# A change to a kernel

A Trainium2 kernel in raw Bass. Each change is traced through the code before it is run; then its result is given, and at the end why.

## The inputs

From the reference program:

~~~python
kernel_name = 'mk_adaln_d2_jaxref_r8_0af8b9'
~~~

The reference program's inputs, by name, type and shape:

~~~text
L0_attn_x: float32 [4, 1024, 128]
L0_attn_qkv_w: float32 [128, 384]
L0_attn_qkv_b: float32 [384]
L0_attn_out_w: float32 [128, 128]
L0_attn_out_b: float32 [128]
L0_attn_proj: float32 [16, 8, 64]
L0_ffn_Wr: float32 [128, 64]
L0_ffn_br: float32 [64]
L0_ffn_Wup: float32 [64, 128, 32]
L0_ffn_bup: float32 [64, 32]
L0_ffn_Wgate: float32 [64, 128, 32]
L0_ffn_bgate: float32 [64, 32]
L0_ffn_Wdown: float32 [64, 32, 128]
L0_ffn_bdown: float32 [64, 128]
L0_c: float32 [4, 128]
L0_wmod: float32 [128, 768]
L1_attn_W_qkv: float32 [384, 128]
L1_attn_W_out: float32 [128, 128]
L1_attn_b_out: float32 [128]
L1_ffn_w_gate: float32 [352, 128]
L1_ffn_w_up: float32 [352, 128]
L1_ffn_w_down: float32 [128, 352]
L1_c: float32 [4, 128]
L1_wmod: float32 [128, 768]
~~~

## The kernel

This version passes the check below. Parts that the changes do not touch are left out, as marked.

~~~python
from contextlib import ExitStack
import concourse.bass as bass
from concourse import mybir
F32 = mybir.dt.float32
F16 = mybir.dt.float16
BF16 = mybir.dt.bfloat16
U32 = mybir.dt.uint32
ALU = mybir.AluOpType
ACT = mybir.ActivationFunctionType
AX = mybir.AxisListType
ds = bass.ds
P = 128
NB = 4
L = 1024
T = NB * L
ST = 512
NC = L // P
WS = 64.0
NH, HD, MF = 16, 8, 64
E, HH = 64, 32
GS, NG = 64, T // 64
BUDGET = NG * 16
EBLK = E * HH // P
FS = 32768.0
LN_EPS = 1e-5
FIRST = 1
I_FF = 352
NBLK = [128, 128, 96]
QW = 6 * P + I_FF
class Chain:
    def __init__(self, eng, sem, turn=None, per=0, first=0):
        self.eng, self.sem, self.turn, self.per, self.n, self.first = eng, sem, turn, per, 0, first
    def __call__(self, ins):
        self.n += 1
        ins.then_inc(self.sem, 1)
        base = 0 if self.turn is None else self.turn * self.per
        self.eng.wait_ge(self.sem, base + self.first + self.n)
    def end(self):
        assert self.turn is None or self.n == self.per, self.n
# ... lines 40 to 47 left out
def fp4_rounding(nc, step, src, n, w):
    sc, rc, xn, m = w["sc"][:, 0:n // 16], w["rc"][:, 0:n // 16], w["xn"][:, 0:n], w["m"][:, 0:n]
    step(nc.vector.tensor_reduce(sc, blocks(src), AX.X, ALU.max, apply_absolute_value=True))
# ... lines 51 to 58 left out
def fp4_quant(nc, step, src, dst, n, w):
    xn = w["xn"][:, 0:n]
# ... lines 61 to 64 left out
def program(nc, x, qkv_w, qkv_b, out_w, out_b, proj, Wr, br, Wup, bup, Wgate, bgate, Wdown, bdown,
# ... lines 66 to 70 left out
    with ctx:
        def sb(name, shape, dt=F32):
            return ctx.enter_context(nc.sbuf_tensor(name, shape, dt))
        def scoped(stage):
            taken = []
            def stand(dma=()):
                for h in taken:
                    nc.sync.sem_inc(h, 16 if h in dma else FIRST)
                nc.all_engine_barrier()
            def clear():
                nums = sorted(h.num for h in taken)
                runs = [n for n in nums if n - 1 not in nums]
                for first in runs:
                    last = next(n for n in nums if n >= first and n + 1 not in nums)
                    nc.gpsimd.sem_clear(range(first, last + 1))
                nc.all_engine_barrier()
            def sem(name):
                taken.append(stage.enter_context(nc.semaphore(name)))
                return taken[-1]
            stage.callback(clear)
            return sem, stand
        bank = [ctx.enter_context(nc.psum_tensor(f"bank{i}", [P, ST], F32)) for i in range(8)]
        XT = sb("XT", [P, T])
        Hhi, Hlo = sb("Hhi", [P, T], F16), sb("Hlo", [P, T], F16)
        ident = sb("ident", [P, P])
        mean_w = sb("mean_w", [P, P])
        centre_w = sb("centre_w", [P, P])
        eps_ln = sb("eps_ln", [P, 1])
        mod = sb("mod", [P, 2, 6, NB])
        ga_bo = sb("ga_bo", [P, 2, NB])
        gb_tile = sb("gb_tile", [P, NB, L // ST])
        Wf = [[sb(f"Wf{i}{j}", [P, NH * MF], F16) for j in "hl"] for i in "qk"]
        Wv = [sb(f"Wv{j}", [P, P], F16) for j in "hl"]
        bf = sb("bf", [P, 8, 2])
        bv = sb("bv", [P, P])
        Wo0 = sb("Wo0", [P, P])
        causal = sb("causal", [P, P])
        Wrs = [sb(f"Wrs{j}", [P, E], F16) for j in "hl"]
        brb = sb("brb", [P, E])
        RS = sb("RS", [P, T // 2])
        keys = sb("keys", [P, T // 2])
        F2 = sb("F2", [P, T], F16)
        Wu = [sb(f"Wu{j}", [P, E * HH], F16) for j in "hl"]
        Wg = [sb(f"Wg{j}", [P, E * HH], F16) for j in "hl"]
        Wd = sb("Wd", [P, EBLK, P])
        bu, bg = sb("bu", [P, EBLK]), sb("bg", [P, EBLK])
        bd = [sb(f"bd{j}", [P, P], F16) for j in "hl"]
        spread = sb("spread", [P, EBLK, P], F16)
        ones16 = sb("ones16", [P, P], F16)
        ones32 = sb("ones32", [P, P])
        W1 = [sb(f"W1{j}", [P, 3 * P], F16) for j in "hl"]
# ... lines 122 to 129 stand in the diff
            wqkT = tb("wqkT", [P, 2 * P])
            projbd = tb("projbd", [P, NH * MF])
            bqk = tb("bqk", [P, 2])
            cT = tb("cT", [P, 2, NB])
            wm = tb("wm", [P, 2, 6 * P])
            bo = tb("bo", [P, 2])
            sgn, mag = tb("sgn", [P, 2, NB]), tb("mag", [P, 2, NB])
            wr_f, bd_f = tb("wr_f", [P, E]), tb("bd_f", [P, P])
            wu_f, wg_f = tb("wu_f", [P, E * HH]), tb("wg_f", [P, E * HH])
            w1_f, wo1_f = tb("w1_f", [P, 3, P]), tb("wo1_f", [P, P])
            wq_n, wq_q = tb("wq_n", [P, QW]), tb("wq_q", [P, QW])
            work = {k: tb("prep_" + k, [P, QW]) for k in ("xn", "m")}
            work |= {k: tb("prep_" + k, [P, QW // 16]) for k in ("sc", "rc")}
# ... lines 143 to 149 stand in the diff
            s_mod = sem("prep_mod")
# ... lines 151 to 163 stand in the diff
                    nc.gpsimd.memset(projbd[:], 0.0).then_inc(s_zero, 1)
                    nc.gpsimd.memset(wq_n[:], 0.0).then_inc(s_zero, 1)
                    pool.wait_ge(s_zero, 2)
                    step(nc.gpsimd.memset(ident[:], 1.0))
                    step(nc.gpsimd.affine_select(out=ident[:], in_=ident[:], compare_op=ALU.is_equal, fill=0.0,
                                                 base=0, pattern=[[-1, P]], channel_multiplier=1))
# ... lines 170 to 172 left out
                    step(nc.gpsimd.memset(mean_w[:], 1.0 / P))
                    step(nc.gpsimd.memset(eps_ln[:], LN_EPS))
                    step(nc.gpsimd.memset(ones16[:], 1.0))
                    step(nc.gpsimd.memset(ones32[:], 1.0))
                    step(nc.gpsimd.memset(spread[:], 1.0))
                    for part in range(2):
                        v = spread[E * part:E * part + E, :, :].rearrange("p k (a c) -> p k a c", c=HH)
# ... lines 180 to 231 stand in the diff
                    for i in range(8):
                        pe.wait_ge(s_x[i], 16)
                        pe.wait_ge(s_xtd[i % 2], i // 2)
                        for c in range(4):
                            t = nc.tensor.transpose(bank[i % 2][:, c * P:(c + 1) * P], xin[:, i, c, :], ident[:])
                        t.then_inc(s_xt[i % 2], 1)
                    pe.wait_ge(s_silu, 1)
                    for l in range(2):
                        for j in range(6):
                            n = (l * 6 + j) * NB
# ... lines 242 to 247 stand in the diff
                    pe.wait_ge(s_wqtd, 1)
                    for i in range(2):
                        for k in range(2):
                            nc.tensor.matmul(bank[4 + 2 * i + k][:, :], wqkT[:, i * P:(i + 1) * P],
                                             projbd[:, k * ST:(k + 1) * ST], start=True, stop=True).then_inc(s_wf, 1)
                    for p in range(8):
# ... lines 254 to 261 stand in the diff
                    pe.wait_ge(s_q4, 1)
                    for k, n in enumerate(NBLK):
                        for i in range(2):
                            nc.tensor.transpose(bank[5 + i][:, k * P:k * P + n],
                                                wq_q[0:n, (3 * i + k) * P:(3 * i + k + 1) * P], ident[0:n, 0:n])
                        t = nc.tensor.transpose(bank[7][0:n, k * P:(k + 1) * P],
# ... lines 268 to 270 left out
                def _(dve):
                    step = Chain(dve, s_dve)
                    dve.wait_ge(s_const, N_CONST)
                    nc.vector.tensor_tensor(centre_w[:], ident[:], mean_w[:], ALU.subtract)
                    dve.wait_ge(s_mod, 1)
                    step(nc.vector.tensor_copy(mod[:].rearrange("p l j b -> p (l j b)"), bank[2][:, 0:12 * NB]))
                    for j in (1, 4):
                        step(nc.vector.tensor_scalar(mod[:, :, j, :], mod[:, :, j, :], 1.0, None, ALU.add))
                    for j in (2, 5):
                        step(nc.vector.tensor_scalar(sgn[:], mod[:, :, j, :], 0.0, 2.0, ALU.is_ge, ALU.mult))
                        step(nc.vector.scalar_tensor_tensor(mag[:], mod[:, :, j, :], -1.0, mod[:, :, j, :], ALU.mult, ALU.max))
                        step(nc.vector.tensor_scalar(mag[:], mag[:], 0.25, None, ALU.max))
                        step(nc.vector.scalar_tensor_tensor(mod[:, :, j, :], sgn[:], 1.0, mag[:], ALU.subtract, ALU.mult))
                    for l in range(2):
                        step(nc.vector.tensor_scalar(ga_bo[:, l, :], mod[:, l, 2, :], bo[:, l:l + 1], None, ALU.mult))
                    step(nc.vector.tensor_copy(gb_tile[:], mod[:, 1, 5, :].unsqueeze(2).to_broadcast([P, NB, L // ST])))
# ... lines 287 to 289 left out
                    for i in range(2):
                        for k in range(2):
                            hi, lo = (Wf[i][j][:, k * ST:(k + 1) * ST] for j in range(2))
                            step(nc.vector.tensor_scalar(hi, bank[4 + 2 * i + k][:, :], WS, None, ALU.mult))
                            step(nc.vector.scalar_tensor_tensor(lo, bank[4 + 2 * i + k][:, :], WS, hi, ALU.mult,
                                                                ALU.subtract))
                    nc.vector.tensor_scalar(bf[:].rearrange("p a b -> p (a b)"), bank[3][:, 0:16], WS, None,
                                            ALU.mult).then_inc(s_wfd, 1)
                    def split(hi, lo, src):
# ... lines 299 to 386 stand in the diff
        while size <= SORTED_RUN:
            m = size // 2
            SORT_LOCAL.append((size, m > 1))
            while m > 1:
                SORT_LOCAL.append((m, False))
                m //= 2
            size *= 2
        def compare_exchange(dst, src, size, flip):
            a = src.rearrange("p (n k) -> p n k", k=size)
            o = dst.rearrange("p (n k) -> p n k", k=size)
# ... lines 397 to 402 left out
        class Router:
            def __init__(self, tag, tmp, sem, ps_c, ps_v):
                def tb(name, shape):
                    return [tmp.enter_context(nc.sbuf_tensor(f"{tag}_{name}{j}", shape, F32)) for j in range(2)]
                self.sq, self.xn, self.rs = (tb(n, [P, ST]) for n in ("sq", "xn", "rs"))
                self.hf = self.sq
                self.pr = tb("pr", [P, 4, E])
                self.mx, self.sm, self.rc = (tb(n, [P, 4]) for n in ("mx", "sm", "rc"))
                self.ps_c, self.ps_v = ps_c, ps_v
                self.s = {n: sem(f"{tag}_{n}") for n in (
# ... lines 413 to 416 left out
            def centre(self, pe, a, u, j):
                nc.tensor.matmul(self.ps_c[j][:, :], centre_w[:], XT[:, ds(a * L + j * ST, ST)], start=True,
                                 stop=True).then_inc(self.s["cen"], 1)
            def variance(self, pe, u, j):
                pe.wait_ge(*self.done(u, j, "sq"))
                nc.tensor.matmul(self.ps_v[j][:, :], mean_w[:], self.sq[j][:], start=True,
                                 stop=True).then_inc(self.s["var"], 1)
            def logits(self, pe, a, u, j):
                pe.wait_ge(*self.done(u, j, "ln"))
                pe.wait_ge(*self.done(u, j, "lo"))
# ... lines 427 to 436 left out
            def square(self, act, u, j):
                act.wait_ge(*self.done(u, j, "cen"))
                nc.scalar.activation(self.sq[j][:], self.ps_c[j][:, :], ACT.Square).then_inc(self.s["sq"], 1)
            def inverse_root(self, act, u):
                for j in range(2):
                    act.wait_ge(*self.done(u, j, "var"))
                    nc.scalar.activation(self.rs[j][:], self.ps_v[j][:, :], ACT.Ln,
                                         bias=eps_ln[:]).then_inc(self.s["ln"], 1)
                for j in range(2):
                    act.wait_ge(*self.done(u, j, "ln"))
                    nc.scalar.activation(self.rs[j][:], self.rs[j][:], ACT.Exp, scale=-0.5).then_inc(self.s["rs"], 1)
            def h_high(self, act, a, u, j):
                act.wait_ge(*self.done(u, j, "xn"))
                act.nop(nofuse=True)
                nc.scalar.activation(Hhi[:, ds(a * L + j * ST, ST)], self.xn[j][:], ACT.Identity,
                                     bias=mod[:, 0, 3, ds(a, 1)],
                                     scale=mod[:, 0, 4, ds(a, 1)]).then_inc(self.s["hi"], 1)
            def exponent(self, act, u, j):
                act.wait_ge(*self.done(u, j, "lg"))
                nc.scalar.activation(self.pr[j][:], self.pr[j][:], ACT.Exp).then_inc(self.s["ex"], 1)
            def take_centred(self, dve, u, j):
                dve.wait_ge(self.s["sort"], FIRST + u * len(SORT_LOCAL))
                dve.wait_ge(*self.done(u, j, "sq"))
                nc.vector.tensor_copy(self.xn[j][:], self.ps_c[j][:, :]).then_inc(self.s["xc"], 1)
            def normalise(self, dve, a, u, j):
                dve.wait_ge(*self.done(u, j, "xc"))
                dve.wait_ge(*self.done(u, j, "rs"))
                nc.vector.tensor_tensor(self.xn[j][:], self.xn[j][:], self.rs[j][:], ALU.mult).then_inc(self.s["xn"], 1)
                dve.wait_ge(*self.done(u, j, "xn"))
                nc.vector.tensor_scalar(self.hf[j][:], self.xn[j][:], mod[:, 0, 4, ds(a, 1)], mod[:, 0, 3, ds(a, 1)],
                                        ALU.mult, ALU.add).then_inc(self.s["h"], 1)
            def h_low(self, dve, a, u, j):
                own = ds(a * L + j * ST, ST)
                dve.wait_ge(*self.done(u, j, "hi"))
                dve.wait_ge(*self.done(u, j, "h"))
                nc.vector.tensor_tensor(Hlo[:, own], self.hf[j][:], Hhi[:, own], ALU.subtract).then_inc(self.s["lo"], 1)
            def less_maximum(self, dve, u, j):
# ... lines 474 to 480 left out
                nc.vector.tensor_tensor(lg[:], lg[:], self.mx[j][:].unsqueeze(2).to_broadcast([P, 4, E]),
                                        ALU.subtract).then_inc(self.s["lg"], 1)
# ... lines 483 to 494 left out
            def sort(self, dve, a, u, first, last):
                own = ds(a * SORTED_RUN, SORTED_RUN)
                for i in range(first, last):
# ... lines 498 to 501 left out
                    src = RS[:, own] if i == 0 else self.xn[(i + 1) % 2][:]
                    dst = keys[:, own] if i == len(SORT_LOCAL) - 1 else self.xn[i % 2][:]
                    compare_exchange(dst, src, *SORT_LOCAL[i]).then_inc(self.s["sort"], 1)
        def causal_attention():
            with ExitStack() as tmp:
                sem, stand = scoped(tmp)
                def tb(name, shape):
                    return tmp.enter_context(nc.sbuf_tensor("att_" + name, shape, F32))
# ... lines 510 to 519 left out
                cT = tb("cT", [P, ST])
# ... lines 521 to 528 left out
                rt = Router("att_rt", tmp, sem, (psO, psS), psF)
# ... lines 530 to 534 left out
                with nc.Block() as block:
                    @block.gpsimd
                    def _(pool):
                        step = Chain(pool, s["preset"], first=FIRST)
                        step(nc.gpsimd.memset(qblk[64:128, :, 0, :], 0.0))
                        step(nc.gpsimd.memset(qblk[0:64, :, 1, :], 0.0))
                        step(nc.gpsimd.memset(v1[:], 0.0))
                        step(nc.gpsimd.memset(v1[:, :, :, :, HD:HD + 1], 1.0))
                    @block.tensor
                    def _(pe):
                        pe.wait_ge(s["preset"], FIRST + 4)
                        def batch(b, a):
# ... lines 547 to 560 left out
                            def out_proj(sc):
                                take_psM()
                                nc.tensor.matmul(psM[:, :], Wo0[:], cT[:], start=True, stop=True).then_inc(s["Y"], 1)
                                free[0] = (s["yd"], b * 2 + sc + 1)
                            for c in range(NC):
                                sc, cc = c // 4, c % 4
                                own = slice(cc * P, cc * P + P)
                                if cc == 0:
                                    cols = ds(b * L + sc * ST, ST)
                                    for p in range(8):
# ... lines 571 to 586 left out
                                        split_mm(nc, psQ[p % 2][:, :], Wf[0][0][:, w], Wf[0][1][:, w], Hhi[:, cols],
                                                 Hlo[:, cols]).then_inc(s["f"], 1)
                                        if p > 1:
                                            pe.wait_ge(s["ka"], FIRST + n - 1)
                                        split_mm(nc, psK[p % 2][:, :], Wf[1][0][:, w], Wf[1][1][:, w], Hhi[:, cols],
                                                 Hlo[:, cols]).then_inc(s["f"], 1)
# ... lines 593 to 682 left out
                    def _(act):
                        def batch(b, a):
# ... lines 685 to 687 left out
                            def gated(sc):
# ... lines 689 to 691 left out
                                nc.scalar.activation(yt[:], psM[:, :], ACT.Identity, bias=ga_bo[:, 0, ds(b, 1)],
                                                     scale=mod[:, 0, 2, ds(b, 1)]).then_inc(s["yd"], 1)
                            for c in range(NC):
                                sc = c // 4
                                if c % 4 == 0:
                                    for p in range(8):
                                        n = b * 32 + sc * 16 + 2 * p
                                        act.wait_ge(s["f"], FIRST + n + 1)
                                        nc.scalar.activation(qblk[0:64, p, 0, :], psQ[p % 2][0:64, :], ACT.Relu,
                                                             bias=bf[0:64, p, 0:1]).then_inc(s["qa"], 1)
# ... lines 702 to 820 left out
                def tb(name, shape, dt=F32):
                    return tmp.enter_context(nc.sbuf_tensor("so_" + name, shape, dt))
# ... lines 823 to 1111 left out
                def tb(name, n, shape=[P, ST]):
                    return [tmp.enter_context(nc.sbuf_tensor(f"ex_{name}{j}", shape, F32)) for j in range(n)]
# ... lines 1114 to 1122 left out
                    def _(sp):
                        def load(t, i):
                            sp.dma_start(pg[i % 4][:], hidden[:, ds(t, 1), 2 * i:2 * i + 2, :].rearrange(
                                "p t k c -> p (t k) c")).then_inc(s_pg[i % 4], 16)
                        def buffer_used(t, i):
                            for k in (2 * i, 2 * i + 1):
                                sp.wait_ge(s_hh[k % 4], FIRST + t * 4 + k // 4 + 1)
                        for i in range(4):
                            load(0, i)
                        with sp.Fori(0, NT - 1) as t:
                            for i in range(4):
                                buffer_used(t, i)
                                load(t, i + 4)
                            for i in range(4):
                                buffer_used(t, i + 4)
                                load(t + 1, i)
                        for i in range(4):
                            buffer_used(NT - 1, i)
                            load(NT - 1, i + 4)
# ... lines 1142 to 1193 left out
        def linear_attention():
            EPS = 1e-6
            NT, CH = T // ST, ST // P
            with ExitStack() as tmp:
                sem, stand = scoped(tmp)
                def tb(name, shape):
                    return tmp.enter_context(nc.sbuf_tensor("la_" + name, shape, F32))
# ... lines 1201 to 1216 left out
                with nc.Block() as block:
                    @block.gpsimd
                    def _(pool):
                        for i in range(4):
                            nc.gpsimd.memset(vt[i][:, P:P + 1], 1.0).then_inc(s_one, 1)
# ... lines 1222 to 1248 left out
                    def _(act):
                        with act.Fori(0, NB) as b:
                            for c in range(NC):
                                i, use = c % 4, b * 2 + c // 4
                                act.wait_ge(s_kv[i], FIRST + use + 1)
                                act.wait_ge(s_acc[i], FIRST + use)
                                nc.scalar.copy(vt[i][:, 0:P], psKV[i][:, P:2 * P]).then_inc(s_v[i], 1)
                    @block.vector
                    def _(dve):
                        with dve.Fori(0, NB) as b:
                            for c in range(NC):
                                i, use = c % 4, b * 2 + c // 4
                                dve.wait_ge(s_v[i], FIRST + use + 1)
                                dve.wait_ge(s_acc[i], FIRST + use)
                                nc.vector.tensor_scalar(kt[i][:], psKV[i][:, 0:P], 0.0, WS * EPS, ALU.max,
                                                        ALU.add).then_inc(s_k[i], 1)
                                if c in (2, 6):
                                    j = c // 4
                                    dve.wait_ge(s_q[j], FIRST + b + 1)
                                    nc.vector.tensor_scalar(qT[:, ds(b * L + j * ST, ST)], psQ[j][:, :], 0.0, WS * EPS,
                                                            ALU.max, ALU.add).then_inc(s_qd[j], 1)
                            dve.wait_ge(s_acc[3], FIRST + b * 2 + 2)
                            nc.vector.tensor_copy(kv[:, ds(b, 1), :].rearrange("p b k -> p (b k)"),
                                                  psA[:, 0:P + 1]).then_inc(s_kvd, 1)
                psN, psD, psT, psO = bank[0:2], bank[2:4], bank[4:6], bank[6:8]
                with nc.Block() as block:
                    @block.tensor
                    def _(pe):
# ... lines 1277 to 1307 left out
                    def _(act):
                        for t in range(NT + 1):
                            if t < NT:
                                upto(act, s_t, t + 1)
                                upto(act, s_o, t - 1)
                                nc.scalar.copy(atT[t % 2][:], psT[t % 2][:, :]).then_inc(s_tc, 1)
                            if t > 0:
                                n, b = t - 1, (t - 1) // 2
                                upto(act, s_o, n + 1)
                                upto(act, s_x, n - 1)
                                nc.scalar.activation(ot[n % 2][:], psO[n % 2][:, :], ACT.Identity,
                                                     bias=ga_bo[:, 1, b:b + 1],
                                                     scale=mod[:, 1, 2, b:b + 1]).then_inc(s_ot, 1)
                    @block.vector
                    def _(dve):
                        for t in range(NT + 2):
                            if t < NT:
                                j = t % 2
                                upto(dve, s_nd, t + 1)
                                nc.vector.tensor_scalar(dn[j][:], psD[j][:, 0:CH], WS * WS * EPS, WS, ALU.add,
                                                        ALU.mult).then_inc(s_dn, 1)
                                upto(dve, s_dn, t + 1)
                                nc.vector.reciprocal(rd[j][:], dn[j][:]).then_inc(s_rd, 1)
                                upto(dve, s_rd, t + 1)
                                upto(dve, s_t, t - 1)
                                nc.vector.tensor_tensor(at[j][:].rearrange("p (c e) -> p c e", e=P),
                                                        psN[j][:, :].rearrange("p (c e) -> p c e", e=P),
                                                        rd[j][:].unsqueeze(2).to_broadcast([P, CH, P]),
                                                        ALU.mult).then_inc(s_at, 1)
                            if t > 1:
                                own = slice((t - 2) * ST, (t - 1) * ST)
                                upto(dve, s_ot, t - 1)
                                nc.vector.tensor_tensor(XT[:, own], XT[:, own], ot[t % 2][:], ALU.add).then_inc(s_x, 1)
        def fp4_network():
            CH = ST // P
            NT = T // ST
            with ExitStack() as tmp:
                sem, stand = scoped(tmp)
                def tb(name, shape, dt=F32):
                    return tmp.enter_context(nc.sbuf_tensor("ff_" + name, shape, dt))
# ... lines 1348 to 1357 left out
                s_hs, s_T1, s_xq, s_T2, s_e2, s_GU, s_sg, s_m, s_T3, s_e3, s_hq, s_Y, s_xo, s_T4, s_e4, s_out, s_dve = (
# ... lines 1359 to 1372 left out
                with nc.Block() as block:
                    @block.tensor
                    def _(pe):
# ... lines 1376 to 1441 left out
                    def _(act):
                        def take_h(t):
                            upto(act, s_T1, t)
                            act.nop(nofuse=True)
                            nc.scalar.copy(hs[:], H32[:, ds(t * ST, ST)]).then_inc(s_hs, 1)
# ... lines 1447 to 1450 left out
                        def silu(t, c):
                            upto(act, s_GU, t * CH + c + 1)
                            upto(act, s_m, t * CH + c - 1)
                            nc.scalar.activation(sg[c % 2][:], psG[c % 2][:, 0:I_FF], ACT.Silu).then_inc(s_sg, 1)
# ... lines 1455 to 1490 left out
                    def _(dve):
# ... lines 1492 to 1506 left out
                        def add_x(t):
                            upto(dve, s_Y, t + 1)
                            upto(dve, s_T4, t)
                            nc.vector.scalar_tensor_tensor(xo[:], psY[:, :], gate[:, ds(t, 1)], XT[:, ds(t * ST, ST)],
                                                           ALU.mult, ALU.add).then_inc(s_xo, 1)
# ... lines 1512 to 1531 left out
                        with dve.Fori(0, NT - 3) as r:
                            step = Chain(dve, s_dve, r, ROUNDING_STEPS + FP4_STEPS, FIRST + before)
                            turn(r + 1, True, True, True)
                            step.end()
                        step = Chain(dve, s_dve, first=FIRST + before + (NT - 3) * (ROUNDING_STEPS + FP4_STEPS))
# ... lines 1537 to 1540 left out
                    def _(pool):
                        with pool.Fori(0, NT) as t:
                            xn, n = work_h["xn"], CH * I_FF
                            pool.wait_ge(s_round, FIRST + t + 1)
                            nc.gpsimd.tensor_tensor(xn[:], xn[:], work_h["m"][:], ALU.subtract).then_inc(s_grid, 1)
                            pool.wait_ge(s_grid, FIRST + t + 1)
                            pool.wait_ge(s_T3, FIRST + t * 3)
                            nc.gpsimd.tensor_tensor(blocks(hq[:]), blocks(xn[:]), by_block(work_h["sc"][:]),
                                                    ALU.mult).then_inc(s_hq, 1)
                    @block.sync
                    def _(sp):
                        with sp.Fori(0, NT) as t:
# ... lines 1553 to 1559 stand in the diff
        layer_norm("ln2", 1, 0)
        linear_attention()
        H32 = sb("H32", [P, T])
        layer_norm("ln3", 1, 3, H32)
        fp4_network()
_INS = ['L0_attn_x', 'L0_attn_qkv_w', 'L0_attn_qkv_b', 'L0_attn_out_w', 'L0_attn_out_b', 'L0_attn_proj',
# ... lines 1566 to 1568 left out
_OUTS = [((NB, L, P), 'float32')]
def kernel(**inputs):
# ... lines 1571 to 1580 left out
    for i, (shape, dtype) in enumerate(_OUTS):
# ... lines 1582 to 1586 left out
~~~

## The check

Each version is built for the chip and then run in the instruction-level simulator with its race detector on. The run must end, and the outputs must be finite and agree with the reference within bounds. A version can fail by a data race, a semaphore race, a deadlock, NaN or inf, wrong values, a read of memory that it has not written, or a refusal by the build. The simulator fills memory that was never written with NaN and refuses most reads of bytes that still belong to an earlier tile.

## Change 1, to the kernel above

~~~diff
--- before.py
+++ after.py
@@ -122,8 +122,84 @@
         Wo1 = sb("Wo1", [P, P])
         wgT, wuT = sb("wgT", [P, I_FF]), sb("wuT", [P, I_FF])
         wdT = sb("wdT", [P, 3, P])
+        def layer_norm_steps(tag, tmp, sem, l, j0, h32=None):
+            NJ = 4
+            def tb(name, dt=F32):
+                return [tmp.enter_context(nc.sbuf_tensor(f"{tag}_{name}{j}", [P, ST], dt)) for j in range(NJ)]
+            sq, rs, xn = tb("sq"), tb("rs"), tb("xn")
+            hf = tb("hf") if h32 is None else None
+            cen, var = bank[0:4], bank[4:8]
+            s_cen, s_sq, s_var, s_ln, s_rs, s_xn, s_h, s_hi, s_lo = (
+                sem(f"{tag}_{n}") for n in ("cen", "sq", "var", "ln", "rs", "xn", "h", "hi", "lo"))
+            cols = lambda t, j: ds(t * NJ * ST + j * ST, ST)
+            def on_pe(pe):
+                with pe.Fori(0, NB // 2) as t:
+                    for j in range(NJ):
+                        pe.wait_ge(s_xn, FIRST + t * NJ)
+                        nc.tensor.matmul(cen[j][:, :], centre_w[:], XT[:, cols(t, j)], start=True,
+                                         stop=True).then_inc(s_cen, 1)
+                    for j in range(NJ):
+                        pe.wait_ge(s_sq, FIRST + t * NJ + j + 1)
+                        pe.wait_ge(s_ln, FIRST + t * NJ)
+                        nc.tensor.matmul(var[j][:, :], mean_w[:], sq[j][:], start=True,
+                                         stop=True).then_inc(s_var, 1)
+            def on_act(act):
+                with act.Fori(0, NB // 2) as t:
+                    for j in range(NJ):
+                        act.wait_ge(s_cen, FIRST + t * NJ + j + 1)
+                        nc.scalar.activation(sq[j][:], cen[j][:, :], ACT.Square).then_inc(s_sq, 1)
+                    for j in range(NJ):
+                        act.wait_ge(s_var, FIRST + t * NJ + j + 1)
+                        act.wait_ge(s_xn, FIRST + t * NJ)
+                        nc.scalar.activation(rs[j][:], var[j][:, :], ACT.Ln, bias=eps_ln[:]).then_inc(s_ln, 1)
+                    for j in range(NJ):
+                        act.wait_ge(s_ln, FIRST + t * NJ + j + 1)
+                        nc.scalar.activation(rs[j][:], rs[j][:], ACT.Exp, scale=-0.5).then_inc(s_rs, 1)
+                    for j in range(NJ):
+                        b = t * 2 + j // 2
+                        act.wait_ge(s_xn, FIRST + t * NJ + j + 1)
+                        dst = Hhi if h32 is None else h32
+                        act.nop(nofuse=True)
+                        nc.scalar.activation(dst[:, cols(t, j)], xn[j][:], ACT.Identity,
+                                             bias=mod[:, l, j0, ds(b, 1)],
+                                             scale=mod[:, l, j0 + 1, ds(b, 1)]).then_inc(s_hi, 1)
+            def on_dve(dve):
+                with dve.Fori(0, NB // 2) as t:
+                    for j in range(NJ):
+                        b = t * 2 + j // 2
+                        dve.wait_ge(s_rs, FIRST + t * NJ + j + 1)
+                        dve.wait_ge(s_hi, FIRST + t * NJ)
+                        nc.vector.tensor_tensor(xn[j][:], cen[j][:, :], rs[j][:], ALU.mult).then_inc(s_xn, 1)
+                        if h32 is None:
+                            dve.wait_ge(s_xn, FIRST + t * NJ + j + 1)
+                            dve.wait_ge(s_lo, FIRST + t * NJ)
+                            nc.vector.tensor_scalar(hf[j][:], xn[j][:], mod[:, l, j0 + 1, ds(b, 1)],
+                                                    mod[:, l, j0, ds(b, 1)], ALU.mult, ALU.add).then_inc(s_h, 1)
+                    if h32 is None:
+                        for j in range(NJ):
+                            dve.wait_ge(s_hi, FIRST + t * NJ + j + 1)
+                            dve.wait_ge(s_h, FIRST + t * NJ + j + 1)
+                            nc.vector.tensor_tensor(Hlo[:, cols(t, j)], hf[j][:], Hhi[:, cols(t, j)],
+                                                    ALU.subtract).then_inc(s_lo, 1)
+            return on_pe, on_act, on_dve
+        def layer_norm(tag, l, j0, h32=None):
+            with ExitStack() as tmp:
+                sem, stand = scoped(tmp)
+                on_pe, on_act, on_dve = layer_norm_steps(tag, tmp, sem, l, j0, h32)
+                stand()
+                with nc.Block() as block:
+                    @block.tensor
+                    def _(pe):
+                        on_pe(pe)
+                    @block.scalar
+                    def _(act):
+                        on_act(act)
+                    @block.vector
+                    def _(dve):
+                        on_dve(dve)
         with ExitStack() as tmp:
             sem, _ = scoped(tmp)
+            ln_sem, ln_stand = scoped(tmp)
             def tb(name, shape, dt=F32):
                 return tmp.enter_context(nc.sbuf_tensor(name, shape, dt))
             w0 = tb("w0", [P, 3 * P])
@@ -143,7 +219,10 @@
             xin = tb("xin", [P, 8, 4, P])
             s_zero = sem("prep_zero")
             s_const = sem("prep_const")
+            s_mods = sem("prep_mods")
             s_load = sem("prep_load")
+            s_wo = sem("prep_wo")
+            s_pool = sem("prep_pool")
             s_ew = sem("prep_ew")
             s_l1 = sem("prep_l1")
             s_silu = sem("prep_silu")
@@ -151,13 +230,53 @@
             s_wqt, s_wqtd = sem("prep_wqt"), sem("prep_wqtd")
             s_wf, s_wfd = sem("prep_wf"), sem("prep_wfd")
             s_q4, s_tr, s_trd = sem("prep_q4"), sem("prep_tr"), sem("prep_trd")
-            s_dve = sem("prep_dve")
+            s_dve, s_lnd = sem("prep_dve"), sem("prep_lnd")
             s_x = [sem(f"prep_x{i}") for i in range(8)]
             s_xt = [sem(f"prep_xt{i}") for i in range(2)]
             s_xtd = [sem(f"prep_xtd{i}") for i in range(2)]
-            n_load = [0, 0, 0]
+            n_load = [0, 0, 0, 0, 0]
             N_CONST = 11
+            ln_pe, ln_act, ln_dve = layer_norm_steps("ln0", tmp, ln_sem, 0, 0)
+            ln_stand()
             with nc.allow_non_contiguous_dma("small transposed weights"), nc.Block() as block:
+                @block.sync
+                def _(sp):
+                    def load(which, s, dst, src):
+                        sp.dma_start(dst, src).then_inc(s, 16)
+                        n_load[which] += 16
+                    load(3, s_mods, cT[:, 0, :], c0.rearrange("b k -> k b"))
+                    load(3, s_mods, cT[:, 1, :], c1.rearrange("b k -> k b"))
+                    load(3, s_mods, wm[:, 0, :], wmod0[:, :])
+                    load(3, s_mods, wm[:, 1, :], wmod1[:, :])
+                    load(3, s_mods, bo[:, 0:1], out_b[:].unsqueeze(1))
+                    load(3, s_mods, bo[:, 1:2], b_out1[:].unsqueeze(1))
+                    load(0, s_load, w0[:], qkv_w[:, :])
+                    for i in range(2):
+                        load(0, s_load, bqk[:, i:i + 1], qkv_b[P * i:P * (i + 1)].unsqueeze(1))
+                    load(0, s_load, bv[:], qkv_b[2 * P:3 * P].partition_broadcast(P))
+                    sp.wait_ge(s_zero, 2)
+                    for h in range(NH):
+                        load(0, s_load, projbd[HD * h:HD * (h + 1), MF * h:MF * (h + 1)], proj[h])
+                    load(2, s_l1, w1_f[:], W_qkv1.rearrange("(a p) d -> p a d", p=P))
+                    load(2, s_l1, wo1_f[:], W_out1[:, :])
+                    for i, w in enumerate((w_gate, w_up)):
+                        for k, n in enumerate(NBLK):
+                            load(2, s_l1, wq_n[0:n, (3 * i + k) * P:(3 * i + k + 1) * P], w[P * k:P * k + n, :])
+                    load(2, s_l1, wq_n[:, 6 * P:QW], w_down[:, :])
+                    load(1, s_ew, wr_f[:], Wr[:, :])
+                    load(1, s_ew, brb[:], br[:].partition_broadcast(P))
+                    load(1, s_ew, wu_f[:].rearrange("p (e h) -> p e h", h=HH), Wup.rearrange("e d h -> d e h"))
+                    load(1, s_ew, wg_f[:].rearrange("p (e h) -> p e h", h=HH), Wgate.rearrange("e d h -> d e h"))
+                    load(1, s_ew, Wd[:], Wdown.rearrange("(k a) h d -> (a h) k d", a=4))
+                    load(1, s_ew, bu[:], bup.rearrange("(k a) h -> (a h) k", a=4))
+                    load(1, s_ew, bg[:], bgate.rearrange("(k a) h -> (a h) k", a=4))
+                    for part in range(2):
+                        load(1, s_ew, bd_f[E * part:E * part + E, :], bdown[:, :])
+                    for h in range(NH):
+                        g, r = 2 * (h // 8) + h % 2, (h // 2) % 4
+                        row = 32 * g + 8 * r
+                        load(4, s_wo, Wo0[row:row + HD, :], out_w[HD * h:HD * (h + 1), :])
+                    sp.wait_ge(s_wo, n_load[4])
                 @block.gpsimd
                 def _(pool):
                     step = Chain(pool, s_const)
@@ -180,52 +299,23 @@
                         step(nc.gpsimd.affine_select(out=v, in_=v, compare_op=ALU.is_equal, fill=0.0, base=0,
                                                      pattern=[[-4, EBLK], [-1, 4], [0, HH]], channel_multiplier=1))
                     assert step.n == N_CONST
-                @block.sync
-                def _(sp):
-                    def load(which, s, dst, src):
-                        sp.dma_start(dst, src).then_inc(s, 16)
-                        n_load[which] += 16
-                    load(0, s_load, w0[:], qkv_w[:, :])
-                    for i in range(2):
-                        load(0, s_load, bqk[:, i:i + 1], qkv_b[P * i:P * (i + 1)].unsqueeze(1))
-                    load(0, s_load, bv[:], qkv_b[2 * P:3 * P].partition_broadcast(P))
-                    for h in range(NH):
-                        g, r = 2 * (h // 8) + h % 2, (h // 2) % 4
-                        row = 32 * g + 8 * r
-                        load(0, s_load, Wo0[row:row + HD, :], out_w[HD * h:HD * (h + 1), :])
-                    load(0, s_load, bo[:, 0:1], out_b[:].unsqueeze(1))
-                    load(0, s_load, bo[:, 1:2], b_out1[:].unsqueeze(1))
-                    load(0, s_load, wm[:, 0, :], wmod0[:, :])
-                    load(0, s_load, wm[:, 1, :], wmod1[:, :])
-                    load(0, s_load, cT[:, 0, :], c0.rearrange("b k -> k b"))
-                    load(0, s_load, cT[:, 1, :], c1.rearrange("b k -> k b"))
-                    sp.wait_ge(s_zero, 2)
-                    for h in range(NH):
-                        load(0, s_load, projbd[HD * h:HD * (h + 1), MF * h:MF * (h + 1)], proj[h])
-                    load(2, s_l1, w1_f[:], W_qkv1.rearrange("(a p) d -> p a d", p=P))
-                    load(2, s_l1, wo1_f[:], W_out1[:, :])
-                    for i, w in enumerate((w_gate, w_up)):
-                        for k, n in enumerate(NBLK):
-                            load(2, s_l1, wq_n[0:n, (3 * i + k) * P:(3 * i + k + 1) * P], w[P * k:P * k + n, :])
-                    load(2, s_l1, wq_n[:, 6 * P:QW], w_down[:, :])
-                    load(1, s_ew, wr_f[:], Wr[:, :])
-                    load(1, s_ew, brb[:], br[:].partition_broadcast(P))
-                    load(1, s_ew, wu_f[:].rearrange("p (e h) -> p e h", h=HH), Wup.rearrange("e d h -> d e h"))
-                    load(1, s_ew, wg_f[:].rearrange("p (e h) -> p e h", h=HH), Wgate.rearrange("e d h -> d e h"))
-                    load(1, s_ew, Wd[:], Wdown.rearrange("(k a) h d -> (a h) k d", a=4))
-                    load(1, s_ew, bu[:], bup.rearrange("(k a) h -> (a h) k", a=4))
-                    load(1, s_ew, bg[:], bgate.rearrange("(k a) h -> (a h) k", a=4))
-                    for part in range(2):
-                        load(1, s_ew, bd_f[E * part:E * part + E, :], bdown[:, :])
+                    pool.wait_ge(s_ew, n_load[1])
+                    step = Chain(pool, s_pool)
+                    for (hi, lo), src in ((Wrs, wr_f), (Wu, wu_f), (Wg, wg_f), (bd, bd_f)):
+                        step(nc.gpsimd.tensor_scalar(src[:], src[:], WS, None, ALU.mult))
+                        step(nc.gpsimd.tensor_copy(hi[:], src[:]))
+                        step(nc.gpsimd.tensor_tensor(lo[:], src[:], hi[:], ALU.subtract))
+                    step(nc.gpsimd.tensor_scalar(bg[:], bg[:], WS, None, ALU.mult))
                 @block.scalar
                 def _(act):
                     for i in range(8):
                         act.dma_start(xin[:, i], x_t[4 * i:4 * i + 4].rearrange("s p d -> p s d")).then_inc(s_x[i], 16)
-                    act.wait_ge(s_load, n_load[0])
-                    nc.scalar.activation(cT[:], cT[:], ACT.Silu).then_inc(s_silu, 1)
                     for i in range(8):
                         act.wait_ge(s_xt[i % 2], i // 2 + 1)
                         nc.scalar.copy(XT[:, i * ST:(i + 1) * ST], bank[i % 2][:, :]).then_inc(s_xtd[i % 2], 1)
+                    act.wait_ge(s_mods, n_load[3])
+                    nc.scalar.activation(cT[:], cT[:], ACT.Silu).then_inc(s_silu, 1)
+                    ln_act(act)
                 @block.tensor
                 def _(pe):
                     pe.wait_ge(s_const, 2)
@@ -242,6 +332,7 @@
                             m = nc.tensor.matmul(bank[2][:, n:n + NB], wm[:, l, j * P:(j + 1) * P], cT[:, l, :],
                                                  start=True, stop=True)
                     m.then_inc(s_mod, 1)
+                    pe.wait_ge(s_load, n_load[0])
                     for i in range(2):
                         t = nc.tensor.transpose(bank[3][:, i * P:(i + 1) * P], w0[:, i * P:(i + 1) * P], ident[:])
                     t.then_inc(s_wqt, 1)
@@ -254,8 +345,12 @@
                         m = nc.tensor.matmul(bank[3][:, 2 * p:2 * p + 2], projbd[:, p * P:(p + 1) * P], bqk[:, :],
                                              start=True, stop=True)
                     m.then_inc(s_wf, 1)
+                    pe.wait_ge(s_wfd, 1)
+                    for i in range(2):
+                        pe.wait_ge(s_xtd[i], 4)
+                    ln_pe(pe)
+                    pe.wait_ge(s_lnd, 1)
                     pe.wait_ge(s_l1, n_load[2])
-                    pe.wait_ge(s_wfd, 1)
                     for i in range(3):
                         nc.tensor.transpose(bank[4][:, i * P:(i + 1) * P], w1_f[:, i, :], ident[:])
                     nc.tensor.transpose(bank[4][:, 3 * P:4 * P], wo1_f[:], ident[:]).then_inc(s_tr, 1)
@@ -299,88 +394,18 @@
                         step(nc.vector.tensor_scalar(hi, src, WS, None, ALU.mult))
                         step(nc.vector.scalar_tensor_tensor(lo, src, WS, hi, ALU.mult, ALU.subtract))
                     split(Wv[0][:], Wv[1][:], w0[:, 2 * P:3 * P])
+                    ln_dve(dve)
+                    nc.vector.drain().then_inc(s_lnd, 1)
                     dve.wait_ge(s_l1, n_load[2])
                     fp4_quant(nc, step, wq_n[:], wq_q[:], QW, work).then_inc(s_q4, 1)
                     dve.wait_ge(s_tr, 1)
                     split(W1[0][:], W1[1][:], bank[4][:, 0:3 * P])
                     nc.vector.tensor_copy(Wo1[:], bank[4][:, 3 * P:4 * P])
-                    dve.wait_ge(s_ew, n_load[1])
-                    split(Wrs[0][:], Wrs[1][:], wr_f[:])
-                    split(Wu[0][:], Wu[1][:], wu_f[:])
-                    split(Wg[0][:], Wg[1][:], wg_f[:])
-                    split(bd[0][:], bd[1][:], bd_f[:])
-                    step(nc.vector.tensor_scalar(bg[:], bg[:], WS, None, ALU.mult))
                     dve.wait_ge(s_tr, 2)
                     nc.vector.tensor_copy(wgT[:], bank[5][:, 0:I_FF])
                     nc.vector.tensor_copy(wuT[:], bank[6][:, 0:I_FF])
                     for k, n in enumerate(NBLK):
                         nc.vector.tensor_copy(wdT[0:n, k, :], bank[7][0:n, k * P:(k + 1) * P])
-        def layer_norm(tag, l, j0, h32=None):
-            NJ = 4
-            with ExitStack() as tmp:
-                sem, stand = scoped(tmp)
-                def tb(name, dt=F32):
-                    return [tmp.enter_context(nc.sbuf_tensor(f"{tag}_{name}{j}", [P, ST], dt)) for j in range(NJ)]
-                sq, rs, xn = tb("sq"), tb("rs"), tb("xn")
-                hf = tb("hf") if h32 is None else None
-                cen, var = bank[0:4], bank[4:8]
-                s_cen, s_sq, s_var, s_ln, s_rs, s_xn, s_h, s_hi, s_lo = (
-                    sem(f"{tag}_{n}") for n in ("cen", "sq", "var", "ln", "rs", "xn", "h", "hi", "lo"))
-                cols = lambda t, j: ds(t * NJ * ST + j * ST, ST)
-                stand()
-                with nc.Block() as block:
-                    @block.tensor
-                    def _(pe):
-                        with pe.Fori(0, NB // 2) as t:
-                            for j in range(NJ):
-                                pe.wait_ge(s_xn, FIRST + t * NJ)
-                                nc.tensor.matmul(cen[j][:, :], centre_w[:], XT[:, cols(t, j)], start=True,
-                                                 stop=True).then_inc(s_cen, 1)
-                            for j in range(NJ):
-                                pe.wait_ge(s_sq, FIRST + t * NJ + j + 1)
-                                pe.wait_ge(s_ln, FIRST + t * NJ)
-                                nc.tensor.matmul(var[j][:, :], mean_w[:], sq[j][:], start=True,
-                                                 stop=True).then_inc(s_var, 1)
-                    @block.scalar
-                    def _(act):
-                        with act.Fori(0, NB // 2) as t:
-                            for j in range(NJ):
-                                act.wait_ge(s_cen, FIRST + t * NJ + j + 1)
-                                nc.scalar.activation(sq[j][:], cen[j][:, :], ACT.Square).then_inc(s_sq, 1)
-                            for j in range(NJ):
-                                act.wait_ge(s_var, FIRST + t * NJ + j + 1)
-                                act.wait_ge(s_xn, FIRST + t * NJ)
-                                nc.scalar.activation(rs[j][:], var[j][:, :], ACT.Ln, bias=eps_ln[:]).then_inc(s_ln, 1)
-                            for j in range(NJ):
-                                act.wait_ge(s_ln, FIRST + t * NJ + j + 1)
-                                nc.scalar.activation(rs[j][:], rs[j][:], ACT.Exp, scale=-0.5).then_inc(s_rs, 1)
-                            for j in range(NJ):
-                                b = t * 2 + j // 2
-                                act.wait_ge(s_xn, FIRST + t * NJ + j + 1)
-                                dst = Hhi if h32 is None else h32
-                                act.nop(nofuse=True)
-                                nc.scalar.activation(dst[:, cols(t, j)], xn[j][:], ACT.Identity,
-                                                     bias=mod[:, l, j0, ds(b, 1)],
-                                                     scale=mod[:, l, j0 + 1, ds(b, 1)]).then_inc(s_hi, 1)
-                    @block.vector
-                    def _(dve):
-                        with dve.Fori(0, NB // 2) as t:
-                            for j in range(NJ):
-                                b = t * 2 + j // 2
-                                dve.wait_ge(s_rs, FIRST + t * NJ + j + 1)
-                                dve.wait_ge(s_hi, FIRST + t * NJ)
-                                nc.vector.tensor_tensor(xn[j][:], cen[j][:, :], rs[j][:], ALU.mult).then_inc(s_xn, 1)
-                                if h32 is None:
-                                    dve.wait_ge(s_xn, FIRST + t * NJ + j + 1)
-                                    dve.wait_ge(s_lo, FIRST + t * NJ)
-                                    nc.vector.tensor_scalar(hf[j][:], xn[j][:], mod[:, l, j0 + 1, ds(b, 1)],
-                                                            mod[:, l, j0, ds(b, 1)], ALU.mult, ALU.add).then_inc(s_h, 1)
-                            if h32 is None:
-                                for j in range(NJ):
-                                    dve.wait_ge(s_hi, FIRST + t * NJ + j + 1)
-                                    dve.wait_ge(s_h, FIRST + t * NJ + j + 1)
-                                    nc.vector.tensor_tensor(Hlo[:, cols(t, j)], hf[j][:], Hhi[:, cols(t, j)],
-                                                            ALU.subtract).then_inc(s_lo, 1)
         SORTED_RUN = L // 2
         SORT_LOCAL = []
         size = 2
@@ -1553,7 +1578,6 @@
                             sp.wait_ge(s_e4, FIRST + t + 1)
                             sp.dma_start(out_t[ds(t * CH, CH)].rearrange("c p d -> p c d"), ot[:]).then_inc(s_out, 16)
                         sp.wait_ge(s_out, 16 + NT * 16)
-        layer_norm("ln0", 0, 0)
         causal_attention()
         route()
         experts()
~~~

### Trace

1. Hunks in order.
   - Hunk 1 factors the layer norm into `layer_norm_steps` (per-engine closures) plus a wrapper `layer_norm`. It also adds a second `scoped(tmp)` to the preparation stage.
   - Hunk 2 adds `s_mods`, `s_wo`, `s_pool`.
   - Hunk 3 adds `s_lnd` and two more `n_load` slots, instantiates "ln0" in the preparation stage, calls `ln_stand()`, and moves the sync body first with its loads split over five counters.
   - Hunk 4 removes the old sync body. The fp16 splits of `Wrs`, `Wu`, `Wg`, `bd` and the scaling of `bg` go to GpSimd. ACT now copies `XT` first, then runs Silu, then `ln_act`.
   - Hunk 5 adds a PE wait on `s_load`.
   - Hunk 6 makes PE wait on `s_wfd` and `s_xtd`, run `ln_pe`, then wait on `s_lnd`.
   - Hunk 7 adds `ln_dve` and a drain on DVE, and removes the moved splits and the old `layer_norm`.
   - Hunk 8 removes the separate `layer_norm("ln0", 0, 0)` call.

2. SBUF space, since 16 tiles of 2048 B now coexist with the preparation tiles.
   - Persistent, first part: XT 16384, Hhi/Hlo 16384, three [P,P] 1536, small ones 260, Wf 8192, Wv 512, bf 64, bv/Wo0/causal 1536, Wrs 256, brb 256. Sum 45380.
   - RS, keys, F2, Wu, Wg, Wd at 8192 each: 94532.
   - bu/bg 128, bd 512, spread 4096, ones 768, W1 1536, Wo1 512, wgT/wuT 2816, wdT 1536: 106436.
   - Preparation: w0 1536, wqkT 1024, projbd 4096, bqk/cT/bo 48, wm 6144, sgn/mag 64, wr_f/bd_f 768, wu_f/wg_f 16384, w1_f/wo1_f 2048, wq_n/wq_q 8960, xn/m 8960, sc/rc 560, xin 16384. Sum 66976.
   - Layer norm: 4 × 4 × 2048 = 32768.
   - Total: 206180 B. The Trainium skill's SBUF page gives about 208 KiB usable, 212992 B. That leaves about 6,600 B, and padding of the few small tiles does not use it up.

3. Load counts. The sync body is traced first, so `n_load` is final before the others read it.
   - `s_mods`: 2 cT + 2 wm + 2 bo = 6 DMAs, 96.
   - `s_load`: w0, 2 bqk, bv, 16 projbd = 20 DMAs, 320.
   - `s_wo`: 16 DMAs, 256.
   - Every wait asks for the full total, so partial completions of several DMAs cannot satisfy it.

4. Does every reader of the split loads still have an order?
   - cT: `act.wait_ge(s_mods, n_load[3])` stands before Silu.
   - wm: PE reads it after `s_silu`, hence after `s_mods`.
   - bo: DVE reads it for `ga_bo` after `s_mod`, which follows `s_silu`.
   - w0, projbd, bqk: PE has `pe.wait_ge(s_load, n_load[0])` before the w0 transposes.
   - DVE reads `w0[:, 2P:3P]` in the Wv split. Printed before it are reads of banks 4 to 7 and 3; their wait on PE is in lines 287 to 289, left out. PE's `s_wqt` and `s_wf` increments lie after its `s_load` wait, and those bank reads can only follow them.
   - Wo0 is closed by the final sync wait; brb, Wd and bu by the pool wait on `s_ew`; bv by PE's wait on `s_load`. All are used in later stages.

5. Does the ACT reorder deadlock? PE transposes chunk i after `s_xtd[i % 2] >= i // 2`: 0 for i=0,1; 1 for i=2,3; 3 for i=6,7. ACT copies chunk i after `s_xt[i % 2] >= i // 2 + 1`. PE reaches `s_silu` only after all eight transposes, and ACT finishes its copies before Silu without needing anything later from PE. Silu needs only DMAs that precede sync's `s_zero` wait. No cycle.

6. GpSimd splits. `pool.wait_ge(s_ew, n_load[1])` covers all four sources and `bg`. For Wu: scale `wu_f` in place by 64, copy to fp16 hi, then `src - hi` into fp16 lo. Each goes through `step`, which waits for completion, so the skill's warning about consecutive Pool instructions is met. Before, hi = fp16(64·src) and lo = 64·src − hi; multiplying by 64 is exact, so the values match. All operands are in SBUF. `s_pool` reaches 13, with no other writer. No DVE line touches these sources now.

7. Layer norm semaphores. `ln_stand()` raises the nine by `FIRST` and ends in a barrier before the Block.
   - t=0: PE waits `s_xn >= 1` and passes, writing cen0 to cen3 in banks 0 to 3. ACT waits `s_cen >= 2..5`. PE var waits `s_sq >= 2..5` and `s_ln >= 1`. DVE waits `s_rs >= 2..5`, then `s_hi >= 1`.
   - t=1, the last trip: PE needs `s_xn >= 5`, met by four multiplies; var needs `s_ln >= 5`; DVE needs `s_hi >= 5` and `s_lo >= 5`, both complete after t=0.
   - Final values are 9. Each semaphore has one incrementing engine after the barrier.

8. Are the banks free when `ln_pe` starts?
   - Banks 0 and 1: last read by ACT's copies of chunks 6 and 7, closed by `s_xtd[i] >= 4` for both.
   - Bank 2: read by DVE's stepped mod copy, completed before `bf`.
   - Bank 3: read by `bf`, which itself raises `s_wfd`.
   - Banks 4 to 7: read by stepped Wf lines, completed before `bf`.
   So `pe.wait_ge(s_wfd, 1)` covers banks 2 to 7. The `s_xtd` waits also publish all of XT.

9. What do the norm's constants rest on?
   - `mean_w` and `eps_ln` come from GpSimd; DVE waited `s_const >= 11`, PE follows DVE through `s_wfd`, and ACT's Ln follows PE through `s_var`.
   - `centre_w` is written by DVE with no increment. Previously a block end lay before its reader; now PE reads it in the same Block. Can the write be outstanding? The next DVE instruction is the stepped mod copy, whose completion DVE waits for, then many more stepped ones, then `bf` raising `s_wfd`. The skill calls the VectorE queue strict FIFO and says its pipeline empties between ops, with even the stale same-engine read gone after one intervening op. Many completed ops intervene, so the write precedes `s_wfd`. This rests on in-order completion within DVE, which a detector has to credit.

10. `mod` as pointer operand: on DVE every write is stepped before `ln_dve`. On ACT the read follows `s_xn`, raised by DVE after those writes.

11. After the norm, PE transposes into bank 4. ACT's last Ln read of banks 4 to 7 raises `s_ln`; ACT waits on it before Exp; Exp raises `s_rs`; DVE's last `xn` waits for that; then `nc.vector.drain().then_inc(s_lnd, 1)`. PE waits `s_lnd >= 1`. A drain is a legitimate place for a completion increment by the skill's PSUM page. DVE needs nothing from PE between its norm and `s_q4`, so no cycle forms.

12. Cleanup. Both `clear` callbacks were registered before any semaphore was taken, and they run after the Block, which closes inside their `ExitStack`, each followed by a barrier and each over its own numbers. "ln0_" names are now made only once. Hhi and Hlo reach attention through the stage-end barriers, with XT unchanged in between.

13. Weighing. Space fits by about 6,600 B, counts agree, and no wait cycle exists. The riskiest new access is PE's read of `centre_w`, closed by `pe.wait_ge(s_wfd, 1)` behind many in-order DVE completions. The residual risks are a detector that does not credit that order, and the mixed-dtype GpSimd subtract. The forecast is a pass.

Verdict before the run: it passes the check (chance of passing: 82 in 100).

### Result

The version passed the check.

## Why change 1 passed

A near version read memory that it had not written, or went out of bounds:

~~~text
RuntimeError: Attempt to read data for sbuf tensor wr_f (id: 59) accessed memory that's uninitialized
~~~

From that version to this one:

~~~diff
--- before.py
+++ after.py
@@ -240,33 +240,4 @@
             ln_stand()
             with nc.allow_non_contiguous_dma("small transposed weights"), nc.Block() as block:
-                @block.gpsimd
-                def _(pool):
-                    step = Chain(pool, s_const)
-                    nc.gpsimd.memset(projbd[:], 0.0).then_inc(s_zero, 1)
-                    nc.gpsimd.memset(wq_n[:], 0.0).then_inc(s_zero, 1)
-                    pool.wait_ge(s_zero, 2)
-                    step(nc.gpsimd.memset(ident[:], 1.0))
-                    step(nc.gpsimd.affine_select(out=ident[:], in_=ident[:], compare_op=ALU.is_equal, fill=0.0,
-                                                 base=0, pattern=[[-1, P]], channel_multiplier=1))
-                    step(nc.gpsimd.memset(causal[:], 1.0))
-                    step(nc.gpsimd.affine_select(out=causal[:], in_=causal[:], compare_op=ALU.is_ge, fill=0.0,
-                                                 base=0, pattern=[[1, P]], channel_multiplier=-1))
-                    step(nc.gpsimd.memset(mean_w[:], 1.0 / P))
-                    step(nc.gpsimd.memset(eps_ln[:], LN_EPS))
-                    step(nc.gpsimd.memset(ones16[:], 1.0))
-                    step(nc.gpsimd.memset(ones32[:], 1.0))
-                    step(nc.gpsimd.memset(spread[:], 1.0))
-                    for part in range(2):
-                        v = spread[E * part:E * part + E, :, :].rearrange("p k (a c) -> p k a c", c=HH)
-                        step(nc.gpsimd.affine_select(out=v, in_=v, compare_op=ALU.is_equal, fill=0.0, base=0,
-                                                     pattern=[[-4, EBLK], [-1, 4], [0, HH]], channel_multiplier=1))
-                    assert step.n == N_CONST
-                    pool.wait_ge(s_ew, n_load[1])
-                    step = Chain(pool, s_pool)
-                    for (hi, lo), src in ((Wrs, wr_f), (Wu, wu_f), (Wg, wg_f), (bd, bd_f)):
-                        step(nc.gpsimd.tensor_scalar(src[:], src[:], WS, None, ALU.mult))
-                        step(nc.gpsimd.tensor_copy(hi[:], src[:]))
-                        step(nc.gpsimd.tensor_tensor(lo[:], src[:], hi[:], ALU.subtract))
-                    step(nc.gpsimd.tensor_scalar(bg[:], bg[:], WS, None, ALU.mult))
                 @block.sync
                 def _(sp):
@@ -307,4 +278,33 @@
                         load(4, s_wo, Wo0[row:row + HD, :], out_w[HD * h:HD * (h + 1), :])
                     sp.wait_ge(s_wo, n_load[4])
+                @block.gpsimd
+                def _(pool):
+                    step = Chain(pool, s_const)
+                    nc.gpsimd.memset(projbd[:], 0.0).then_inc(s_zero, 1)
+                    nc.gpsimd.memset(wq_n[:], 0.0).then_inc(s_zero, 1)
+                    pool.wait_ge(s_zero, 2)
+                    step(nc.gpsimd.memset(ident[:], 1.0))
+                    step(nc.gpsimd.affine_select(out=ident[:], in_=ident[:], compare_op=ALU.is_equal, fill=0.0,
+                                                 base=0, pattern=[[-1, P]], channel_multiplier=1))
+                    step(nc.gpsimd.memset(causal[:], 1.0))
+                    step(nc.gpsimd.affine_select(out=causal[:], in_=causal[:], compare_op=ALU.is_ge, fill=0.0,
+                                                 base=0, pattern=[[1, P]], channel_multiplier=-1))
+                    step(nc.gpsimd.memset(mean_w[:], 1.0 / P))
+                    step(nc.gpsimd.memset(eps_ln[:], LN_EPS))
+                    step(nc.gpsimd.memset(ones16[:], 1.0))
+                    step(nc.gpsimd.memset(ones32[:], 1.0))
+                    step(nc.gpsimd.memset(spread[:], 1.0))
+                    for part in range(2):
+                        v = spread[E * part:E * part + E, :, :].rearrange("p k (a c) -> p k a c", c=HH)
+                        step(nc.gpsimd.affine_select(out=v, in_=v, compare_op=ALU.is_equal, fill=0.0, base=0,
+                                                     pattern=[[-4, EBLK], [-1, 4], [0, HH]], channel_multiplier=1))
+                    assert step.n == N_CONST
+                    pool.wait_ge(s_ew, n_load[1])
+                    step = Chain(pool, s_pool)
+                    for (hi, lo), src in ((Wrs, wr_f), (Wu, wu_f), (Wg, wg_f), (bd, bd_f)):
+                        step(nc.gpsimd.tensor_scalar(src[:], src[:], WS, None, ALU.mult))
+                        step(nc.gpsimd.tensor_copy(hi[:], src[:]))
+                        step(nc.gpsimd.tensor_tensor(lo[:], src[:], hi[:], ALU.subtract))
+                    step(nc.gpsimd.tensor_scalar(bg[:], bg[:], WS, None, ALU.mult))
                 @block.scalar
                 def _(act):
~~~

The new GpSimd splits were the easiest place to break. `pool.wait_ge(s_ew, n_load[1])` takes `n_load[1]` as a plain Python number at the moment the body is traced, and only `load` in the sync body raises it. Here `def _(sp)` stands before `def _(pool)`, so the nine `load(1, s_ew, ...)` DMAs have already counted 9 × 16 = 144. The wait therefore asks for the full total before `wr_f`, `wu_f`, `wg_f`, `bd_f` and `bg` are read. Full increments mean the data has landed, as the Trainium skill's DMA page states.

The near version differs only in order: the GpSimd body comes first. There `n_load[1]` is still 0, the wait passes at once, and the first new instruction, `tensor_scalar(src[:], src[:], WS, ...)` on `wr_f`, reads a tile that no DMA has filled. The message names exactly that tensor. The deciding rule comes from the code: a count built while tracing must be complete where it is read. The engines run in parallel either way.

The older GpSimd body used no load count, so its place before sync was harmless there, with the `s_ew` wait in the later DVE body.

On a chip. No chip run of this version is shown, and a pass in the simulator leaves that open.

The trace in hindsight. The forecast was right. Step 3 decided it: "The sync body is traced first, so `n_load` is final before the others read it", applied to the split sources in step 6. Step 3 lists three totals but not the one for `s_ew`, which is 144. The sums recount to 206180 B, about 6,600 B free, and 13 increments of `s_pool`. Step 13 ranked the `centre_w` read as riskiest, while the near run points at the `s_ew` wait. The pass settles both stated doubts for the checker: the order of `centre_w` and the GpSimd subtract with fp16 operands. Step 4 rested in part on left-out lines for the DVE wait before the `w0` read.

To carry over. When a wait whose threshold is a Python counter filled by another engine's body moves to a different body, check that the body that fills the counter is traced first; otherwise the wait asks for too little and passes early.
